# A change to a kernel

A Trainium2 kernel in raw Bass. Each change is traced through the code before it is run; then its result is given, and at the end why.

## The inputs

From the reference program:

~~~python
kernel_name = 'mk_gnn_preln_d1_gnn_r8_ac0864'
_drawn_inputs = setup_inputs
def setup_inputs(seed: int=0):
    np.random.seed(seed)
    _w = jnp.asarray
    def _rec_inputs():
        import jax
        import jax.numpy as jnp
        _gk = jax.random.key(seed)
        x = -0.0005121 + 1.001 * jax.random.normal(jax.random.fold_in(_gk, 1), (12500, 64), jnp.float32)
        src = jax.random.randint(jax.random.fold_in(_gk, 2), (200000,), 0, 12500, jnp.int32)
        dst = jnp.minimum((12500 * jax.random.uniform(jax.random.fold_in(_gk, 3), (200000,)) ** 2.0).astype(jnp.int32), 99999)
        _o = jnp.argsort(dst, stable=True)
        src = src[_o]
        dst = dst[_o]
        return (x, src, dst)
    x, src, dst = _rec_inputs()
    def _L0_gnn_setup():
        import jax, jax.numpy as jnp
        import numpy as np
        N_NODES = 6250
        N_EDGES = 100000
        D_FEAT = 64
        D_HID = 128
        key = jax.random.key(seed)
        k_hid, k_w1, k_w2, k_src, k_dst = jax.random.split(key, 5)
        hid = jax.random.normal(k_hid, (N_NODES, D_FEAT), dtype=jnp.float32)
        W1 = jax.random.normal(k_w1, (2 * D_FEAT, D_HID), dtype=jnp.float32) * (1.0 / np.sqrt(2 * D_FEAT))
        b1 = jnp.zeros((D_HID,), dtype=jnp.float32)
        W2 = jax.random.normal(k_w2, (D_HID, D_FEAT), dtype=jnp.float32) * (1.0 / np.sqrt(D_HID))
        b2 = jnp.zeros((D_FEAT,), dtype=jnp.float32)
        src_idx = jax.random.randint(k_src, (N_EDGES,), 0, N_NODES, dtype=jnp.int64 if jax.config.jax_enable_x64 else jnp.int32)
        dst_idx = jax.random.randint(k_dst, (N_EDGES,), 0, N_NODES, dtype=jnp.int64 if jax.config.jax_enable_x64 else jnp.int32)
        return {'hid': hid, 'W1': W1, 'b1': b1, 'W2': W2, 'b2': b2, 'src_idx': src_idx, 'dst_idx': dst_idx}
    _L0_gnn_all = _L0_gnn_setup()
    _L0_gnn_in = {k: v for k, v in _L0_gnn_all.items() if k in ('W1', 'b1', 'W2', 'b2')}
    del _L0_gnn_all
    return {'x': x, 'src': src, 'dst': dst, 'L0_gnn_W1': _L0_gnn_in['W1'], 'L0_gnn_b1': _L0_gnn_in['b1'], 'L0_gnn_W2': _L0_gnn_in['W2'], 'L0_gnn_b2': _L0_gnn_in['b2']}
def setup_inputs(seed=0):
    import zlib
    import numpy as np
    out = dict(_drawn_inputs(seed))
    spreads = {'L0_gnn_b1': (0.0, 0.1), 'L0_gnn_b2': (0.0, 0.1)}
    factors = {}
    for name, (base, spread) in spreads.items():
        noise = np.random.default_rng([zlib.crc32(name.encode()), seed]).standard_normal(out[name].shape)
        drawn = base * np.exp(spread * noise) if base else spread * noise
        out[name] = jnp.asarray(drawn.astype(out[name].dtype))
    for name, factor in factors.items():
        out[name] = (out[name] * factor).astype(out[name].dtype)
    return out
~~~

## The kernel

This version passes the check below. Parts that the changes do not touch are left out, as marked.

~~~python
from contextlib import ExitStack
import concourse.bass as bass
from concourse import mybir
F32 = mybir.dt.float32
BF16 = mybir.dt.bfloat16
I32 = mybir.dt.int32
ALU = mybir.AluOpType
ACT = mybir.ActivationFunctionType
AX = mybir.AxisListType
NODES, FEAT, HID, EDGES = 12500, 64, 128, 200000
EPS = 1e-5
NP = 125
NT = NODES // NP
GT = 10
GROUPS = NT // GT
SPLIT = 112
XT = 20
LOADS = NT // XT
GC = GT * FEAT
WIN = 128
QE = 512
QUADS = -(-EDGES // QE)
FULL = EDGES // QE
REST = EDGES - FULL * QE
CHUNKS = -(-EDGES // 128)
QT = -(-QUADS // 128)
RING = 12
PAD = 65535
MOST = NODES // WIN + 2
ACOLS = 12800
LEAD = 9
MEMBERS = 4
BT = 4
BATCHES = NT // BT
STORES = (0, 6, 12, 18, 23, BATCHES)
PLACES = RING * 4 * HID // (BT * FEAT)
POOL_BATCHES = 4
EARLY = 4
LAG = 3
CENTRED, HS, STAGES = 4, 3, 3
def gnn_kernel(nc, x, src, dst, W1, b1, W2, b2, out):
    p_table = nc.dram_tensor("p_table", [NODES, HID], F32).ap()
    q_table = nc.dram_tensor("q_table", [NODES + WIN, HID], F32).ap()
    ctx = ExitStack()
    with ctx:
        def sb(name, shape, dt=F32):
            return ctx.enter_context(nc.sbuf_tensor(name, shape, dt))
        def sem(name):
            return ctx.enter_context(nc.semaphore(name))
        def sems(names):
            return [sem(n) for n in names.split()]
        ident = sb("ident", [128, 128])
# ... lines 53 to 55 left out
        w1 = sb("w1", [128, 2, 2, HID])
        b1_all = sb("b1_all", [NP, HID])
        w2 = sb("w2", [HID, 128])
        b2_all = sb("b2_all", [NP, FEAT])
        xs = sb("xs", [NP, NT, FEAT])
        area = sb("area", [128, ACOLS])
        count = area[0:1, :]
        def of_area(rows, at, k, cols, **dims):
            return area[0:rows, at + k * cols:at + (k + 1) * cols].rearrange("p (a b) -> p a b", **dims)
        hs = [of_area(NP, 0, k, GC, a=GT) for k in range(HS)]
        ht = [of_area(128, HS * GC, n, NP * GT // 2, a=GT // 2) for n in range(GROUPS)]
        stage = [of_area(NP, HS * GC + NT * NP // 2, k, GT * HID, a=GT) for k in range(STAGES)]
        mean = sb("mean", [NP, NT])
        total = sb("total", [NP, NT])
        stats = sb("stats", [NP, 2, 3, GT])
        eps = sb("eps", [NP, 1])
        acc = sb("acc", [128, ACOLS])
        NE = QT * QE
# ... lines 74 to 79 left out
        spans_i = sb("spans_i", [1, QT * 128], I32)
# ... lines 81 to 87 left out
        g = sb("g", [128, RING, 4 * HID])
        qw = sb("qw", [WIN, RING, HID])
        rows = g[:, :, :].rearrange("p k c -> p (k c)")
        b2_any = rows[0:NP, :].rearrange("p (b t f) -> p b t f", t=BT, f=FEAT)
        centred = [rows[0:NP, k * GC:(k + 1) * GC].rearrange("p (t f) -> p t f", t=GT) for k in range(CENTRED)]
        windows_of = g[0:1, 1, :].bitcast(I32)
        member = sb("member", [128, MEMBERS, 4, WIN])
# ... lines 95 to 97 left out
        spread = sb("spread", [WIN, 2, 4, 128])
        z = sb("z", [128, 2, 4 * HID])
        r = sb("r", [128, 2, 4 * HID])
        count_t = sb("count_t", [NP, NT])
        most, inverse, any_edge = mean, total, b1_all[:, 0:NT]
        zeros = spread[:, 1, 3, :]
        real = r[:, 0, :]
        bank = [ctx.enter_context(nc.psum_tensor(f"bank{i}", [128, 512], F32)) for i in range(8)]
        z_bank, u_bank, t_bank = bank[0:2], bank[2:4], [bank[4 + k][:, :].bitcast(BF16) for k in (0, 1)]
        c_bank = bank[6:8]
        h_bank, rows_bank = bank[0:2], [bank[2:5], bank[5:8]]
        rows_ready, rows_in, rows_used, w_loaded, m_made, m_copied, m_turned, m_spread, q_spread, z_made, r_made, \
            u_made, u_added, item_done, all_added = sems(
                "rows_ready rows_in rows_used w_loaded m_made m_copied m_turned m_spread q_spread z_made r_made "
                "u_made u_added item_done all_added")
        high_done, real_done, span_done, span_psum, span_done_i, widest_done, windows_shifted, windows_counted = sems(
            "high_done real_done span_done span_psum span_done_i widest_done windows_shifted windows_counted")
        eps_there = sem("eps_there")
        consts, pads, w1_zero, zeroed, w_in, b1_in, w2_in, b2_in, src_in, dst_in, q_pad = sems(
            "consts pads w1_zero zeroed w_in b1_in w2_in b2_in src_in dst_in q_pad")
# ... lines 118 to 124 left out
        all_out = [32 * len(range(k, GROUPS, STAGES)) for k in range(STAGES)]
        q_all_out = [32 * len(range((k - GROUPS) % STAGES, GROUPS, STAGES)) for k in range(STAGES)]
        u_zero, count_zero = sems("u_zero count_zero")
        idx_ready, member_done, member16_done, t_psum, c_psum, spread_done, zq_done, z_done, r_done, u_psum, u_done, \
            c_done = sems("idx_ready member_done member16_done t_psum c_psum spread_done zq_done z_done r_done u_psum "
                          "u_done c_done")
        gathered = [sem(f"gathered{k}") for k in range(RING)]
        window_in = [sem(f"window_in{k}") for k in range(RING)]
        count_in, any_done, most_done, inverse_done, b2_first, b2_scaled, b2_added, o_psum, res_done, out_done = sems(
            "count_in any_done most_done inverse_done b2_first b2_scaled b2_added o_psum res_done out_done")
        block = ctx.enter_context(nc.Block())
        x_v = x.rearrange("(p t) f -> p t f", t=NT)
        out_v = out.rearrange("(p t) f -> p t f", t=NT)
        p_v = p_table.rearrange("(p t) h -> p t h", t=NT)
        q_v = q_table[0:NODES, :].rearrange("(p t) h -> p t h", t=NT)
        def columns_of(table, t):
            return table[:, QE * t:QE * (t + 1)].rearrange("e (q c) -> e c q", c=4)
# ... lines 142 to 145 left out
        def rounds(eng, first, last, step):
            whole = (last - first) // RING
            with eng.Fori(0, whole) as i:
                for j in range(first, first + RING):
                    step(i * RING + j, j % RING, i + j // RING)
            for n in range(first + whole * RING, last):
                step(n, n % RING, n // RING)
        def chunks_of(n):
            return CHUNKS - 4 * n if isinstance(n, int) and n == QUADS - 1 else 4
        def if_one_window(eng, fast, general):
            eng.wait_ge(widest_done, 1)
            most_nodes = eng.value_load(widest[0:1, 0:1], min_val=0, max_val=NODES - 1)
            with eng.If(most_nodes < WIN):
                fast()
            with eng.Else():
                general()
        def window_start(eng, low_n, j):
            return nc.s_assert_within(eng.snap(low_n + j * WIN), 0, NODES - 1, skip_runtime_bounds_check_because=
                                      "the quad's windows start at or below its largest dst")
# ... lines 165 to 167 left out
        def items(eng, per_quad, per_window, after=None):
            count_items = eng.alloc_register("items")
            eng.reg_mov(count_items, 1)
            eng.wait_ge(windows_counted, 1)
            with eng.Fori(0, QUADS) as n:
                if per_quad:
                    per_quad(n)
                quad_windows = eng.value_load(windows_of[0:1, bass.ds(n, 1)], min_val=0, max_val=MOST)
                with eng.Fori(0, quad_windows) as j:
                    per_window(n, j, eng.snap(count_items))
                    eng.reg_add(count_items, count_items, 1)
                if after:
                    after(n)
            return eng.snap(count_items)
        def done(n):
            return n + (1 + RING)
        @block.sync
        def _(sp):
# ... lines 186 to 221 left out
            def fast():
                rounds(sp, 0, QUADS, load_window)
                sp.wait_ge(c_done, done(QUADS - 1))
            def general():
                def load_general(n, j, m):
                    low_n = sp.value_load(base_i[0:1, bass.ds(n, 1)], min_val=0, max_val=NODES - 1)
                    at = window_start(sp, low_n, j)
                    sp.wait_ge(item_done, m)
                    sp.dma_start(qw[:, 0, :], q_table[bass.ds(at, WIN), :]).then_inc(w_loaded, 16)
                items(sp, None, load_general)
                sp.wait_ge(all_added, 1)
            if_one_window(sp, fast, general)
            sp.dma_start(count_t[:, :], count[:, 0:NODES].rearrange("o (p t) -> o p t", t=NT)).then_inc(count_in, 16)
            for b, end in zip(STORES, STORES[1:]):
                s = slice(BT * b, BT * end)
                sp.wait_ge(res_done, BT * end)
                sp.dma_start(out_v[0:SPLIT, s, :], xs[0:SPLIT, s, :]).then_inc(out_done, 16)
                sp.dma_start(out_v[SPLIT:NP, s, :], xs[SPLIT:NP, s, :]).then_inc(out_done, 16)
            sp.wait_ge(out_done, 32 * (len(STORES) - 1))
        @block.gpsimd
        def _(pool):
            nc.gpsimd.memset(src_i[:, QT - 1, :], 0).then_inc(pads, 1)
            nc.gpsimd.memset(dst_i[:, QT - 1, :], PAD).then_inc(pads, 1)
            nc.gpsimd.memset(w1[:, :, :, :], 0.0).then_inc(w1_zero, 1)
            nc.gpsimd.memset(w2[:, :], 0.0).then_inc(w1_zero, 1)
            nc.gpsimd.memset(eps[:, :], EPS).then_inc(eps_there, 1)
            nc.gpsimd.memset(ident[:, :], 0.0).then_inc(consts, 1)
            pool.wait_ge(consts, 1)
            nc.gpsimd.affine_select(out=ident[:, :], in_=ident[:, :], compare_op=ALU.not_equal, fill=1.0,
                                    base=0, pattern=[[-1, 128]], channel_multiplier=1).then_inc(consts, 1)
            pool.wait_ge(consts, 2)
            nc.gpsimd.tensor_copy(ident16[:, :], ident[:, :]).then_inc(consts, 1)
            nc.gpsimd.iota(columns[:, :], pattern=[[1, WIN]], base=0, channel_multiplier=0,
                           allow_small_or_imprecise_dtypes=True).then_inc(consts, 1)
# ... lines 256 to 278 left out
            def gather(n, k, use):
                ready = pool.to_reg(n + 1)
                pool.wait_ge(p_out[0], all_out[0])
                pool.wait_ge(idx_ready, ready)
                for j in range(chunks_of(n)):
                    nc.gpsimd.indirect_dma_start(
                        out=g[:, k, j * HID:(j + 1) * HID], out_offset=None, in_=p_table,
                        in_offset=bass.IndirectOffsetOnAxis(ap=idx[:, k, j:j + 1], axis=0)).then_inc(gathered[k], 16)
            def general():
                first_rows_in(pool)
                def gather_general(n):
# ... lines 290 to 292 left out
                    for j in range(4):
                        nc.gpsimd.indirect_dma_start(
                            out=g[:, 0, j * HID:(j + 1) * HID], out_offset=None, in_=p_table,
                            in_offset=bass.IndirectOffsetOnAxis(ap=idx[:, 0, j:j + 1], axis=0)).then_inc(rows_in, 16)
                with pool.Fori(0, QUADS) as n:
                    gather_general(n)
            for n in range(RING):
                gather(n, n, 0)
            if_one_window(pool, lambda: rounds(pool, RING, QUADS, gather), general)
            pool.wait_ge(b2_in, 16)
            pool.wait_ge(any_done, 1)
            for b in range(BATCHES):
                s = slice(BT * b, BT * (b + 1))
                if b < POOL_BATCHES:
                    nc.gpsimd.tensor_tensor(b2_any[:, b], any_edge[:, s].unsqueeze(2).to_broadcast([NP, BT, FEAT]),
                                            b2_all[:, :].unsqueeze(1).to_broadcast([NP, BT, FEAT]),
                                            ALU.mult).then_inc(b2_first, 1)
                    pool.wait_ge(b2_first, b + 1)
                else:
                    pool.wait_ge(b2_scaled, BT * (b - POOL_BATCHES + 1))
                nc.gpsimd.tensor_tensor(xs[:, s, :], xs[:, s, :], b2_any[:, b % PLACES], ALU.add).then_inc(b2_added, 1)
        @block.scalar
        def _(act):
            nc.scalar.preload_act_table(ACT.Sqrt)
            act.dma_start(b1_all[:, :], b1.rearrange("(o h) -> o h", o=1).to_broadcast([NP, HID])).then_inc(b1_in, 16)
            act.dma_start(b2_all[:, :], b2.rearrange("(o f) -> o f", o=1).to_broadcast([NP, FEAT])).then_inc(b2_in, 16)
            act.wait_ge(w1_zero, 2)
            for half in (0, 1):
                act.dma_start(w1[FEAT * half:FEAT * (half + 1), half, :, :],
                              W1.rearrange("(a f) h -> f a h", a=2)).then_inc(w_in, 16)
            act.dma_start(w2[:, 0:FEAT], W2).then_inc(w2_in, 16)
            def root_of(n):
                act.wait_ge(ss_done, n + 1)
                nc.scalar.activation(stats[:, n % 2, 1, :], stats[:, n % 2, 0, :], ACT.Sqrt, bias=eps[:, :],
                                     scale=1.0 / FEAT).then_inc(std_done, 1)
            def ht_of(n):
                act.wait_ge(ht_psum, n + 1)
# ... lines 330 to 353 left out
            for n in range(RING):
                nc.scalar.copy(idx[:, n, :], src_e[:, n * 4:n * 4 + 4]).then_inc(idx_ready, 1)
            act.wait_ge(base_psum, 1)
            nc.scalar.copy(base[:, :], bank[0][:, :]).then_inc(base_done, 1)
            act.wait_ge(dst_table, QT)
            act.wait_ge(zeroed, 1)
            nc.scalar.copy(acc[:, :], zeros[:, 0:1].to_broadcast([128, ACOLS])).then_inc(u_zero, 1)
            for credit in (member16_done, spread_done, r_done):
                act.sem_inc(credit, RING)
            def indices_of(n, k):
                act.wait_ge(z_done, done(n - RING))
                nc.scalar.copy(idx[:, k, :], src_e[:, bass.ds(n * 4, 4)]).then_inc(idx_ready, 1)
            def spread_of(n, k, use):
                act.wait_ge(t_psum, done(n))
                act.wait_ge(zq_done, done(n - 2))
                w = 128 * chunks_of(n)
                nc.scalar.copy(spread[:, k % 2, :, :].rearrange("p c e -> p (c e)")[:, 0:w],
                               t_bank[k % 2][:, 0:w]).then_inc(spread_done, 1)
            def relu(n, k, use):
                w = HID * chunks_of(n)
                act.wait_ge(z_done, done(n))
                act.wait_ge(u_psum, done(n - 2))
                nc.scalar.activation(r[:, k % 2, 0:w], z[:, k % 2, 0:w], ACT.Relu).then_inc(r_done, 1)
            def member16_of(n, k, use):
                act.wait_ge(member_done, done(n))
                act.wait_ge(u_psum, done(n - MEMBERS))
                c = chunks_of(n)
                nc.scalar.copy(member16[:, k % MEMBERS, 0:c, :], member[:, k % MEMBERS, 0:c, :]).then_inc(member16_done, 1)
            def quads(n, k, use):
                here = isinstance(n, int)
                if not here or RING <= n + LEAD < QUADS:
                    indices_of(n + LEAD, (k + LEAD) % RING)
                if here and n == 2:
                    act.wait_ge(q_pad, 16)
                    act.wait_ge(count_zero, 16)
                if not here or 1 <= n <= QUADS:
                    spread_of(n - 1, (k - 1) % RING, 0)
                if not here or 2 <= n <= QUADS + 1:
                    relu(n - 2, (k - 2) % RING, 0)
                if not here or n < QUADS:
                    member16_of(n, k, 0)
            def fast():
                for n in range(LAG):
                    quads(n, n, 0)
                rounds(act, LAG, QUADS - LEAD, quads)
                for n in range(QUADS - LEAD, QUADS + LAG):
                    quads(n, n % RING, n // RING)
            def general():
# ... lines 402 to 405 left out
                def window_general(n, j, m):
                    act.wait_ge(m_made, m)
                    nc.scalar.copy(member16[:, 0, :, :], member[:, 0, :, :]).then_inc(m_copied, 1)
                    act.wait_ge(m_turned, m)
                    nc.scalar.copy(spread[:, 0, :, :].rearrange("p c e -> p (c e)"), t_bank[0][:, 0:512])\
                        .then_inc(m_spread, 1)
                    act.wait_ge(z_made, m)
                    nc.scalar.activation(r[:, 0, :], z[:, 0, :], ACT.Relu).then_inc(r_made, 1)
                items(act, indices_general, window_general)
            if_one_window(act, fast, general)
            act.wait_ge(b2_in, 16)
            act.wait_ge(any_done, 1)
            for t in range(BT * POOL_BATCHES, NT):
                if t % BT == 0 and t >= BT * PLACES:
                    act.wait_ge(b2_added, t // BT - PLACES + 1)
                nc.scalar.activation(b2_any[:, t // BT % PLACES, t % BT, :], b2_all[:, :], ACT.Copy,
                                     scale=any_edge[:, t:t + 1]).then_inc(b2_scaled, 1)
        @block.vector
        def _(dve):
            def mean_of(n):
                s = slice(n * GT, (n + 1) * GT)
                dve.wait_ge(x_in[n * GT // XT], 32)
                nc.vector.tensor_reduce(total[:, s], xs[:, s, :], AX.X, ALU.add).then_inc(total_done, 1)
                dve.wait_ge(total_done, n + 1)
                nc.vector.tensor_scalar(mean[:, s], total[:, s], 1.0 / FEAT, None, ALU.mult).then_inc(mean_done, 1)
# ... lines 431 to 443 left out
            def rel_of(t):
                dve.wait_ge(dst_psum, t + 1)
                w = base[:, 128 * t:128 * (t + 1)].rearrange("e (o q) -> e o q", o=1)
                nc.vector.tensor_tensor(columns_of(rel_e, t), tile_of(bank[t % 2]), w.to_broadcast([128, 4, 128]),
                                        ALU.subtract).then_inc(dst_table, 1)
# ... lines 449 to 485 left out
            for n in range(GROUPS):
# ... lines 487 to 492 left out
                for m, t, w in parts(GT):
                    nc.vector.tensor_tensor(stage[k][:, t:t + w, :],
                                            rows_bank[n % 2][m][0:NP, 0:HID * w].rearrange("p (t h) -> p t h", t=w),
                                            b1_all[:, :].unsqueeze(1).to_broadcast([NP, w, HID]),
                                            ALU.add).then_inc(q_staged, 1)
                if n < QT:
                    rel_of(n)
            for credit in (member_done, z_done, u_done, c_done):
                dve.sem_inc(credit, RING)
            def members_of(n, k, use):
                dve.wait_ge(u_psum, done(n - MEMBERS))
                dve.wait_ge(member16_done, done(n - MEMBERS))
                for j in range(chunks_of(n)):
                    last = nc.vector.tensor_scalar(member[:, k % MEMBERS, j, :], columns[:, :],
                                                   rel_e[:, bass.ds(n * 4 + j, 1)], None, ALU.is_equal)
                last.then_inc(member_done, 1)
            def add_rows(n, k, use):
                w = HID * chunks_of(n)
                dve.wait_ge(zq_done, done(n))
                dve.wait_ge(gathered[k], use * 64 + 16 * chunks_of(n))
                dve.wait_ge(r_done, done(n - 2))
                nc.vector.tensor_tensor(z[:, k % 2, 0:w], z_bank[k % 2][:, 0:w], g[:, k, 0:w],
                                        ALU.add).then_inc(z_done, 1)
            def window_of(n, of):
                at = dve.value_load(base_i[0:1, bass.ds(n, 1)], min_val=0, max_val=NODES - 1)
                return of[:, bass.ds(at, WIN)]
            def add_counts(n, k, use):
                c = window_of(n, count)
                dve.wait_ge(c_psum, done(n))
                dve.wait_ge(c_done, done(n - 1))
                nc.vector.tensor_tensor(c, c, c_bank[k % 2][0:1, 0:WIN], ALU.add).then_inc(c_done, 1)
            def add_sums(n, k, use):
                u = window_of(n, acc)
                dve.wait_ge(u_psum, done(n))
                dve.wait_ge(u_done, done(n - 1))
                nc.vector.tensor_tensor(u, u, u_bank[k % 2][:, 0:WIN], ALU.add).then_inc(u_done, 1)
            def scales():
                dve.wait_ge(count_in, 16)
                nc.vector.tensor_scalar(any_edge[:, :], count_t[:, :], 1.0, None, ALU.min).then_inc(any_done, 1)
                nc.vector.tensor_scalar(most[:, :], count_t[:, :], 1.0, None, ALU.max).then_inc(most_done, 1)
                dve.wait_ge(most_done, 1)
                nc.vector.reciprocal(inverse[:, :], most[:, :]).then_inc(inverse_done, 1)
            def quads(n, k, use):
                here = isinstance(n, int)
                if not here or n < QUADS:
                    members_of(n, k, 0)
                if here and n == 1:
                    dve.wait_ge(count_zero, 16)
                if not here or 1 <= n <= QUADS:
                    add_counts(n - 1, (k - 1) % RING, 0)
                if not here or 2 <= n <= QUADS + 1:
                    add_rows(n - 2, (k - 2) % RING, use - (1 if k < 2 else 0))
                if here and n == QUADS + 1:
                    scales()
                if here and n == 3:
                    dve.wait_ge(u_zero, 1)
                if not here or n >= 3:
                    add_sums(n - 3, (k - 3) % RING, 0)
            def fast():
                for n in range(LAG):
                    quads(n, n, 0)
                rounds(dve, LAG, QUADS - LEAD, quads)
                for n in range(QUADS - LEAD, QUADS + LAG):
                    quads(n, n % RING, n // RING)
            def general():
# ... lines 558 to 568 left out
                def window_general(n, j, m):
                    low_n = dve.value_load(base_i[0:1, bass.ds(n, 1)], min_val=0, max_val=NODES - 1)
                    at = window_start(dve, low_n, j)
                    u, c = acc[:, bass.ds(at, WIN)], count[:, bass.ds(at, WIN)]
                    gathers = dve.to_reg((n + 1) * 64)
                    dve.wait_ge(item_done, m)
                    for k in range(4):
                        last = nc.vector.tensor_scalar(member[:, 0, k, :], columns[:, :], shift[:, bass.ds(j, 1)],
                                                       rel_e[:, bass.ds(n * 4 + k, 1)], ALU.add, ALU.is_equal)
                    last.then_inc(m_made, 1)
                    dve.wait_ge(q_spread, m)
                    dve.wait_ge(rows_in, gathers)
                    nc.vector.tensor_tensor(z[:, 0, :], z_bank[0][:, :], g[:, 0, :], ALU.add).then_inc(z_made, 1)
                    dve.wait_ge(u_made, m)
                    nc.vector.tensor_tensor(u, u, u_bank[0][:, 0:WIN], ALU.add).then_inc(u_added, 1)
                    dve.wait_ge(u_added, m)
                    nc.vector.tensor_tensor(c, c, c_bank[0][0:1, 0:WIN], ALU.add).then_inc(item_done, 1)
                def quad_done(n):
                    dve.sem_inc(rows_used, 1)
                dve.wait_ge(item_done, items(dve, None, window_general, quad_done))
                dve.sem_inc(all_added, 1)
                scales()
            if_one_window(dve, fast, general)
            dve.wait_ge(inverse_done, 1)
            for b in range(BATCHES):
                dve.wait_ge(o_psum, b + 1)
                dve.wait_ge(b2_added, b + 1)
                for t in range(BT * b, BT * (b + 1)):
                    nc.vector.scalar_tensor_tensor(xs[:, t, :], bank[b % 8][0:NP, 128 * (t % BT):128 * (t % BT) + FEAT],
                                                   inverse[:, t:t + 1], xs[:, t, :],
                                                   ALU.mult, ALU.add).then_inc(res_done, 1)
        @block.tensor
        def _(pe):
            def transposed(table, t, to, psum):
                for c in range(4):
                    last = nc.tensor.transpose(to[:, 128 * c:128 * (c + 1)], table[:, t, 128 * c:128 * (c + 1)],
                                               ident[:, :])
                last.then_inc(psum, 1)
# ... lines 607 to 649 left out
            for n in range(GROUPS):
# ... lines 651 to 655 left out
                if n < QT:
                    if n < 2:
                        pe.wait_ge(*((base_done, 1), (span_done_i, 1))[n])
                    else:
                        pe.wait_ge(dst_table, n - 1)
                    transposed(dst_f, n, bank[n % 2], dst_psum)
            pe.wait_ge(q_staged, 3 * GROUPS)
            for credit in (t_psum, c_psum, zq_done, u_psum):
                pe.sem_inc(credit, RING)
            def spread_q(n, k, use):
                pe.wait_ge(spread_done, done(n))
                pe.wait_ge(window_in[k], use * 16 + 16)
                pe.wait_ge(z_done, done(n - 2))
                for j in range(chunks_of(n)):
                    last = nc.tensor.matmul(z_bank[k % 2][:, HID * j:HID * (j + 1)], spread[:, k % 2, j, :],
                                            qw[:, k, :], start=True, stop=True)
                last.then_inc(zq_done, 1)
            def sum_edges(n, k, use):
                pe.wait_ge(r_done, done(n))
                pe.wait_ge(u_done, done(n - 2))
                sums = u_bank[k % 2]
                chunks = chunks_of(n)
                for c in range(chunks):
                    last = nc.tensor.matmul(sums[:, 0:WIN], r[:, k % 2, HID * c:HID * (c + 1)],
                                            member[:, k % MEMBERS, c, :], start=c == 0, stop=c == chunks - 1)
                last.then_inc(u_psum, 1)
            def transpose_members(n, k, use):
                pe.wait_ge(member16_done, done(n))
                pe.wait_ge(spread_done, done(n - 2))
                for c in range(chunks_of(n)):
                    last = nc.tensor.transpose(t_bank[k % 2][:, 128 * c:128 * (c + 1)], member16[:, k % MEMBERS, c, :],
                                               ident16[:, :])
                last.then_inc(t_psum, 1)
                pe.wait_ge(c_done, done(n - 2))
                for c in range(chunks_of(n)):
                    last = nc.tensor.matmul(c_bank[k % 2][0:1, 0:WIN], ones16[:, :], member16[:, k % MEMBERS, c, :],
                                            start=c == 0, stop=c == chunks_of(n) - 1)
                last.then_inc(c_psum, 1)
            def quads(n, k, use):
                here = isinstance(n, int)
                if not here or 1 <= n <= QUADS:
                    spread_q(n - 1, (k - 1) % RING, use - (0 if k else 1))
                if not here or 2 <= n <= QUADS + 1:
                    sum_edges(n - 2, (k - 2) % RING, 0)
                if not here or n < QUADS:
                    transpose_members(n, k, 0)
            def fast():
                for n in range(LAG):
                    quads(n, n, 0)
                rounds(pe, LAG, QUADS - LEAD, quads)
                for n in range(QUADS - LEAD, QUADS + LAG):
                    quads(n, n % RING, n // RING)
                pe.wait_ge(u_done, done(QUADS - 1))
                pe.wait_ge(c_done, done(QUADS - 1))
            def general():
                def window_general(n, j, m):
                    loads = pe.to_reg(m * 16)
                    pe.wait_ge(m_copied, m)
                    for c in range(4):
                        last = nc.tensor.transpose(t_bank[0][:, 128 * c:128 * (c + 1)], member16[:, 0, c, :],
                                                   ident16[:, :])
                    last.then_inc(m_turned, 1)
                    pe.wait_ge(m_spread, m)
                    pe.wait_ge(w_loaded, loads)
                    for c in range(4):
                        last = nc.tensor.matmul(z_bank[0][:, HID * c:HID * (c + 1)], spread[:, 0, c, :], qw[:, 0, :],
                                                start=True, stop=True)
                    last.then_inc(q_spread, 1)
                    pe.wait_ge(r_made, m)
                    for c in range(4):
                        nc.tensor.matmul(u_bank[0][:, 0:WIN], r[:, 0, HID * c:HID * (c + 1)], member[:, 0, c, :],
                                         start=c == 0, stop=c == 3)
                    for c in range(4):
                        last = nc.tensor.matmul(c_bank[0][0:1, 0:WIN], ones16[:, :], member16[:, 0, c, :],
                                                start=c == 0, stop=c == 3)
                    last.then_inc(u_made, 1)
                items(pe, None, window_general)
                pe.wait_ge(all_added, 1)
            if_one_window(pe, fast, general)
            pe.wait_ge(w2_in, 16)
            for b in range(BATCHES):
                if b >= 8:
                    pe.wait_ge(res_done, BT * (b - 7))
                for t in range(BT):
                    node = slice(BT * b + t, BT * b + t + (NP - 1) * NT + 1, NT)
                    last = nc.tensor.matmul(bank[b % 8][0:NP, 128 * t:128 * (t + 1)], acc[:, node], w2[:, :],
                                            start=True, stop=True)
                last.then_inc(o_psum, 1)
_INS = ["x", "src", "dst", "L0_gnn_W1", "L0_gnn_b1", "L0_gnn_W2", "L0_gnn_b2"]
def kernel(**inputs):
# ... lines 746 to 751 left out
    for name in _INS:
        a = _np.ascontiguousarray(inputs[name])
        arrays[f"in_{name}_dram"] = a
        args.append(nc.dram_tensor(f"in_{name}_dram", a.shape, _mybir.dt.from_np(a.dtype), kind="ExternalInput").ap())
    out = nc.dram_tensor("out_0_dram", [NODES, FEAT], F32, kind="ExternalOutput").ap()
# ... lines 757 to 760 left out
~~~

## The check

Each version is built for the chip and then run in the instruction-level simulator with its race detector on. The run must end, and the outputs must be finite and agree with the reference within bounds. A version can fail by a data race, a semaphore race, a deadlock, NaN or inf, wrong values, a read of memory that it has not written, or a refusal by the build. The simulator fills memory that was never written with NaN and refuses most reads of bytes that still belong to an earlier tile. The race detector takes semaphore waits and drains, with what follows from them, as order. Queue order serves between TensorE's matmuls and transposes, except in the row-tile case below; on another engine it does not order a compute instruction's write after an earlier compute instruction's read, whatever the distance. It also counts as data races, when nothing orders them, two engines on one PSUM bank and 32-partition quadrant, reads included; two matmuls from different row tiles of one tiling mode into one bank and quadrant; and two Pool instructions in which different Q7 cores both read or both write the same 16 partitions, the cores being counted from each operand's start partition. A wait on an engine's compute instruction covers its earlier compute instructions. Most reads of SBUF or PSUM bytes last written under another tensor's name are refused, padding included.

## Change 1, to the kernel above

~~~diff
--- before.py
+++ after.py
@@ -33,10 +33,9 @@
 BT = 4
 BATCHES = NT // BT
 STORES = (0, 6, 12, 18, 23, BATCHES)
-PLACES = RING * 4 * HID // (BT * FEAT)
-POOL_BATCHES = 4
+SHARED = tuple(range(1, 22, 2))
 EARLY = 4
-LAG = 3
+LAG = 4
 CENTRED, HS, STAGES = 4, 3, 3
 def gnn_kernel(nc, x, src, dst, W1, b1, W2, b2, out):
     p_table = nc.dram_tensor("p_table", [NODES, HID], F32).ap()
@@ -56,7 +55,7 @@
         w1 = sb("w1", [128, 2, 2, HID])
         b1_all = sb("b1_all", [NP, HID])
         w2 = sb("w2", [HID, 128])
-        b2_all = sb("b2_all", [NP, FEAT])
+        b2_row = sb("b2_row", [1, 128])
         xs = sb("xs", [NP, NT, FEAT])
         area = sb("area", [128, ACOLS])
         count = area[0:1, :]
@@ -88,7 +87,7 @@
         g = sb("g", [128, RING, 4 * HID])
         qw = sb("qw", [WIN, RING, HID])
         rows = g[:, :, :].rearrange("p k c -> p (k c)")
-        b2_any = rows[0:NP, :].rearrange("p (b t f) -> p b t f", t=BT, f=FEAT)
+        scaled = rows[0:NP, :].rearrange("p (b t f) -> p b t f", t=BT, f=FEAT)
         centred = [rows[0:NP, k * GC:(k + 1) * GC].rearrange("p (t f) -> p t f", t=GT) for k in range(CENTRED)]
         windows_of = g[0:1, 1, :].bitcast(I32)
         member = sb("member", [128, MEMBERS, 4, WIN])
@@ -98,8 +97,10 @@
         spread = sb("spread", [WIN, 2, 4, 128])
         z = sb("z", [128, 2, 4 * HID])
         r = sb("r", [128, 2, 4 * HID])
-        count_t = sb("count_t", [NP, NT])
-        most, inverse, any_edge = mean, total, b1_all[:, 0:NT]
+        most, inverse = mean, total
+        count_t = b1_all[:, 0:NT]
+        sums_u = w1[:, 0, :, :]
+        sums_c = spans_i.bitcast(F32)[:, :].rearrange("o (k w) -> o k w", w=WIN)
         zeros = spread[:, 1, 3, :]
         real = r[:, 0, :]
         bank = [ctx.enter_context(nc.psum_tensor(f"bank{i}", [128, 512], F32)) for i in range(8)]
@@ -107,9 +108,9 @@
         c_bank = bank[6:8]
         h_bank, rows_bank = bank[0:2], [bank[2:5], bank[5:8]]
         rows_ready, rows_in, rows_used, w_loaded, m_made, m_copied, m_turned, m_spread, q_spread, z_made, r_made, \
-            u_made, u_added, item_done, all_added = sems(
+            u_made, u_moved, c_moved, v_made, v_added, item_done, all_added = sems(
                 "rows_ready rows_in rows_used w_loaded m_made m_copied m_turned m_spread q_spread z_made r_made "
-                "u_made u_added item_done all_added")
+                "u_made u_moved c_moved v_made v_added item_done all_added")
         high_done, real_done, span_done, span_psum, span_done_i, widest_done, windows_shifted, windows_counted = sems(
             "high_done real_done span_done span_psum span_done_i widest_done windows_shifted windows_counted")
         eps_there = sem("eps_there")
@@ -125,13 +126,14 @@
         all_out = [32 * len(range(k, GROUPS, STAGES)) for k in range(STAGES)]
         q_all_out = [32 * len(range((k - GROUPS) % STAGES, GROUPS, STAGES)) for k in range(STAGES)]
         u_zero, count_zero = sems("u_zero count_zero")
-        idx_ready, member_done, member16_done, t_psum, c_psum, spread_done, zq_done, z_done, r_done, u_psum, u_done, \
-            c_done = sems("idx_ready member_done member16_done t_psum c_psum spread_done zq_done z_done r_done u_psum "
-                          "u_done c_done")
+        idx_ready, member_done, member16_done, t_psum, c_psum, spread_done, zq_done, z_done, r_done, u_psum, v_psum, \
+            v_done, c_done, c_copied, u_copied = sems(
+                "idx_ready member_done member16_done t_psum c_psum spread_done zq_done z_done r_done u_psum v_psum "
+                "v_done c_done c_copied u_copied")
         gathered = [sem(f"gathered{k}") for k in range(RING)]
         window_in = [sem(f"window_in{k}") for k in range(RING)]
-        count_in, any_done, most_done, inverse_done, b2_first, b2_scaled, b2_added, o_psum, res_done, out_done = sems(
-            "count_in any_done most_done inverse_done b2_first b2_scaled b2_added o_psum res_done out_done")
+        b2_zero, count_in, most_done, inverse_done, o_psum, scaled_done, added_done, res_done, out_done = sems(
+            "b2_zero count_in most_done inverse_done o_psum scaled_done added_done res_done out_done")
         block = ctx.enter_context(nc.Block())
         x_v = x.rearrange("(p t) f -> p t f", t=NT)
         out_v = out.rearrange("(p t) f -> p t f", t=NT)
@@ -179,6 +181,8 @@
                 if after:
                     after(n)
             return eng.snap(count_items)
+        def shared(b):
+            return sum(k < b for k in SHARED)
         def done(n):
             return n + (1 + RING)
         @block.sync
@@ -234,7 +238,8 @@
             sp.dma_start(count_t[:, :], count[:, 0:NODES].rearrange("o (p t) -> o p t", t=NT)).then_inc(count_in, 16)
             for b, end in zip(STORES, STORES[1:]):
                 s = slice(BT * b, BT * end)
-                sp.wait_ge(res_done, BT * end)
+                sp.wait_ge(res_done, BT * (end - shared(end)))
+                sp.wait_ge(added_done, shared(end))
                 sp.dma_start(out_v[0:SPLIT, s, :], xs[0:SPLIT, s, :]).then_inc(out_done, 16)
                 sp.dma_start(out_v[SPLIT:NP, s, :], xs[SPLIT:NP, s, :]).then_inc(out_done, 16)
             sp.wait_ge(out_done, 32 * (len(STORES) - 1))
@@ -244,6 +249,7 @@
             nc.gpsimd.memset(dst_i[:, QT - 1, :], PAD).then_inc(pads, 1)
             nc.gpsimd.memset(w1[:, :, :, :], 0.0).then_inc(w1_zero, 1)
             nc.gpsimd.memset(w2[:, :], 0.0).then_inc(w1_zero, 1)
+            nc.gpsimd.memset(b2_row[:, :], 0.0).then_inc(b2_zero, 1)
             nc.gpsimd.memset(eps[:, :], EPS).then_inc(eps_there, 1)
             nc.gpsimd.memset(ident[:, :], 0.0).then_inc(consts, 1)
             pool.wait_ge(consts, 1)
@@ -299,28 +305,21 @@
             for n in range(RING):
                 gather(n, n, 0)
             if_one_window(pool, lambda: rounds(pool, RING, QUADS, gather), general)
-            pool.wait_ge(b2_in, 16)
-            pool.wait_ge(any_done, 1)
-            for b in range(BATCHES):
+            for m, b in enumerate(SHARED):
                 s = slice(BT * b, BT * (b + 1))
-                if b < POOL_BATCHES:
-                    nc.gpsimd.tensor_tensor(b2_any[:, b], any_edge[:, s].unsqueeze(2).to_broadcast([NP, BT, FEAT]),
-                                            b2_all[:, :].unsqueeze(1).to_broadcast([NP, BT, FEAT]),
-                                            ALU.mult).then_inc(b2_first, 1)
-                    pool.wait_ge(b2_first, b + 1)
-                else:
-                    pool.wait_ge(b2_scaled, BT * (b - POOL_BATCHES + 1))
-                nc.gpsimd.tensor_tensor(xs[:, s, :], xs[:, s, :], b2_any[:, b % PLACES], ALU.add).then_inc(b2_added, 1)
+                pool.wait_ge(scaled_done, BT * (m + 1))
+                nc.gpsimd.tensor_tensor(xs[:, s, :], xs[:, s, :], scaled[:, m], ALU.add).then_inc(added_done, 1)
         @block.scalar
         def _(act):
             nc.scalar.preload_act_table(ACT.Sqrt)
             act.dma_start(b1_all[:, :], b1.rearrange("(o h) -> o h", o=1).to_broadcast([NP, HID])).then_inc(b1_in, 16)
-            act.dma_start(b2_all[:, :], b2.rearrange("(o f) -> o f", o=1).to_broadcast([NP, FEAT])).then_inc(b2_in, 16)
             act.wait_ge(w1_zero, 2)
             for half in (0, 1):
                 act.dma_start(w1[FEAT * half:FEAT * (half + 1), half, :, :],
                               W1.rearrange("(a f) h -> f a h", a=2)).then_inc(w_in, 16)
             act.dma_start(w2[:, 0:FEAT], W2).then_inc(w2_in, 16)
+            act.wait_ge(b2_zero, 1)
+            act.dma_start(b2_row[:, 0:FEAT], b2.rearrange("(o f) -> o f", o=1)).then_inc(b2_in, 16)
             def root_of(n):
                 act.wait_ge(ss_done, n + 1)
                 nc.scalar.activation(stats[:, n % 2, 1, :], stats[:, n % 2, 0, :], ACT.Sqrt, bias=eps[:, :],
@@ -358,7 +357,7 @@
             act.wait_ge(dst_table, QT)
             act.wait_ge(zeroed, 1)
             nc.scalar.copy(acc[:, :], zeros[:, 0:1].to_broadcast([128, ACOLS])).then_inc(u_zero, 1)
-            for credit in (member16_done, spread_done, r_done):
+            for credit in (member16_done, spread_done, r_done, c_copied, u_copied):
                 act.sem_inc(credit, RING)
             def indices_of(n, k):
                 act.wait_ge(z_done, done(n - RING))
@@ -369,6 +368,15 @@
                 w = 128 * chunks_of(n)
                 nc.scalar.copy(spread[:, k % 2, :, :].rearrange("p c e -> p (c e)")[:, 0:w],
                                t_bank[k % 2][:, 0:w]).then_inc(spread_done, 1)
+            def copy_counts(n, k, use):
+                act.wait_ge(c_psum, done(n))
+                act.wait_ge(v_psum, done(n - 4))
+                act.wait_ge(c_done, done(n - 4))
+                nc.scalar.copy(sums_c[:, k % 4, :], c_bank[k % 2][0:1, 0:WIN]).then_inc(c_copied, 1)
+            def copy_sums(n, k, use):
+                act.wait_ge(u_psum, done(n))
+                act.wait_ge(v_psum, done(n - 2))
+                nc.scalar.copy(sums_u[:, k % 2, :], u_bank[k % 2][:, 0:WIN]).then_inc(u_copied, 1)
             def relu(n, k, use):
                 w = HID * chunks_of(n)
                 act.wait_ge(z_done, done(n))
@@ -388,6 +396,13 @@
                     act.wait_ge(count_zero, 16)
                 if not here or 1 <= n <= QUADS:
                     spread_of(n - 1, (k - 1) % RING, 0)
+                if here and n == 1:
+                    act.wait_ge(span_done_i, 1)
+                    act.wait_ge(widest_done, 1)
+                if not here or 1 <= n <= QUADS:
+                    copy_counts(n - 1, (k - 1) % RING, 0)
+                if not here or 3 <= n <= QUADS + 2:
+                    copy_sums(n - 3, (k - 3) % RING, 0)
                 if not here or 2 <= n <= QUADS + 1:
                     relu(n - 2, (k - 2) % RING, 0)
                 if not here or n < QUADS:
@@ -411,15 +426,17 @@
                         .then_inc(m_spread, 1)
                     act.wait_ge(z_made, m)
                     nc.scalar.activation(r[:, 0, :], z[:, 0, :], ACT.Relu).then_inc(r_made, 1)
+                    act.wait_ge(u_made, m)
+                    nc.scalar.copy(sums_u[:, 0, :], u_bank[0][:, 0:WIN]).then_inc(u_moved, 1)
+                    nc.scalar.copy(sums_c[:, 0, :], c_bank[0][0:1, 0:WIN]).then_inc(c_moved, 1)
                 items(act, indices_general, window_general)
             if_one_window(act, fast, general)
-            act.wait_ge(b2_in, 16)
-            act.wait_ge(any_done, 1)
-            for t in range(BT * POOL_BATCHES, NT):
-                if t % BT == 0 and t >= BT * PLACES:
-                    act.wait_ge(b2_added, t // BT - PLACES + 1)
-                nc.scalar.activation(b2_any[:, t // BT % PLACES, t % BT, :], b2_all[:, :], ACT.Copy,
-                                     scale=any_edge[:, t:t + 1]).then_inc(b2_scaled, 1)
+            act.wait_ge(inverse_done, 1)
+            for m, b in enumerate(SHARED):
+                act.wait_ge(o_psum, b + 1)
+                for t in range(BT):
+                    nc.scalar.activation(scaled[:, m, t, :], bank[b % 8][0:NP, 128 * t:128 * t + FEAT], ACT.Copy,
+                                         scale=inverse[:, BT * b + t:BT * b + t + 1]).then_inc(scaled_done, 1)
         @block.vector
         def _(dve):
             def mean_of(n):
@@ -497,7 +514,7 @@
                                             ALU.add).then_inc(q_staged, 1)
                 if n < QT:
                     rel_of(n)
-            for credit in (member_done, z_done, u_done, c_done):
+            for credit in (member_done, z_done, v_done, c_done):
                 dve.sem_inc(credit, RING)
             def members_of(n, k, use):
                 dve.wait_ge(u_psum, done(n - MEMBERS))
@@ -518,17 +535,16 @@
                 return of[:, bass.ds(at, WIN)]
             def add_counts(n, k, use):
                 c = window_of(n, count)
-                dve.wait_ge(c_psum, done(n))
+                dve.wait_ge(c_copied, done(n))
                 dve.wait_ge(c_done, done(n - 1))
-                nc.vector.tensor_tensor(c, c, c_bank[k % 2][0:1, 0:WIN], ALU.add).then_inc(c_done, 1)
-            def add_sums(n, k, use):
-                u = window_of(n, acc)
-                dve.wait_ge(u_psum, done(n))
-                dve.wait_ge(u_done, done(n - 1))
-                nc.vector.tensor_tensor(u, u, u_bank[k % 2][:, 0:WIN], ALU.add).then_inc(u_done, 1)
+                nc.vector.tensor_tensor(c, c, sums_c[:, k % 4, :], ALU.add).then_inc(c_done, 1)
+            def add_products(n, k, use):
+                v = window_of(n, acc)
+                dve.wait_ge(v_psum, done(n))
+                dve.wait_ge(v_done, done(n - 1))
+                nc.vector.tensor_tensor(v, v, u_bank[k % 2][:, 2 * WIN:3 * WIN], ALU.add).then_inc(v_done, 1)
             def scales():
                 dve.wait_ge(count_in, 16)
-                nc.vector.tensor_scalar(any_edge[:, :], count_t[:, :], 1.0, None, ALU.min).then_inc(any_done, 1)
                 nc.vector.tensor_scalar(most[:, :], count_t[:, :], 1.0, None, ALU.max).then_inc(most_done, 1)
                 dve.wait_ge(most_done, 1)
                 nc.vector.reciprocal(inverse[:, :], most[:, :]).then_inc(inverse_done, 1)
@@ -544,10 +560,10 @@
                     add_rows(n - 2, (k - 2) % RING, use - (1 if k < 2 else 0))
                 if here and n == QUADS + 1:
                     scales()
-                if here and n == 3:
+                if here and n == 4:
                     dve.wait_ge(u_zero, 1)
-                if not here or n >= 3:
-                    add_sums(n - 3, (k - 3) % RING, 0)
+                if not here or n >= 4:
+                    add_products(n - 4, (k - 4) % RING, 0)
             def fast():
                 for n in range(LAG):
                     quads(n, n, 0)
@@ -569,7 +585,7 @@
                 def window_general(n, j, m):
                     low_n = dve.value_load(base_i[0:1, bass.ds(n, 1)], min_val=0, max_val=NODES - 1)
                     at = window_start(dve, low_n, j)
-                    u, c = acc[:, bass.ds(at, WIN)], count[:, bass.ds(at, WIN)]
+                    v, c = acc[:, bass.ds(at, WIN)], count[:, bass.ds(at, WIN)]
                     gathers = dve.to_reg((n + 1) * 64)
                     dve.wait_ge(item_done, m)
                     for k in range(4):
@@ -579,10 +595,10 @@
                     dve.wait_ge(q_spread, m)
                     dve.wait_ge(rows_in, gathers)
                     nc.vector.tensor_tensor(z[:, 0, :], z_bank[0][:, :], g[:, 0, :], ALU.add).then_inc(z_made, 1)
-                    dve.wait_ge(u_made, m)
-                    nc.vector.tensor_tensor(u, u, u_bank[0][:, 0:WIN], ALU.add).then_inc(u_added, 1)
-                    dve.wait_ge(u_added, m)
-                    nc.vector.tensor_tensor(c, c, c_bank[0][0:1, 0:WIN], ALU.add).then_inc(item_done, 1)
+                    dve.wait_ge(v_made, m)
+                    nc.vector.tensor_tensor(v, v, u_bank[0][:, 2 * WIN:3 * WIN], ALU.add).then_inc(v_added, 1)
+                    dve.wait_ge(v_added, m)
+                    nc.vector.tensor_tensor(c, c, sums_c[:, 0, :], ALU.add).then_inc(item_done, 1)
                 def quad_done(n):
                     dve.sem_inc(rows_used, 1)
                 dve.wait_ge(item_done, items(dve, None, window_general, quad_done))
@@ -591,8 +607,9 @@
             if_one_window(dve, fast, general)
             dve.wait_ge(inverse_done, 1)
             for b in range(BATCHES):
+                if b in SHARED:
+                    continue
                 dve.wait_ge(o_psum, b + 1)
-                dve.wait_ge(b2_added, b + 1)
                 for t in range(BT * b, BT * (b + 1)):
                     nc.vector.scalar_tensor_tensor(xs[:, t, :], bank[b % 8][0:NP, 128 * (t % BT):128 * (t % BT) + FEAT],
                                                    inverse[:, t:t + 1], xs[:, t, :],
@@ -659,8 +676,10 @@
                     else:
                         pe.wait_ge(dst_table, n - 1)
                     transposed(dst_f, n, bank[n % 2], dst_psum)
+            pe.wait_ge(w2_in, 16)
+            pe.wait_ge(b2_in, 16)
             pe.wait_ge(q_staged, 3 * GROUPS)
-            for credit in (t_psum, c_psum, zq_done, u_psum):
+            for credit in (t_psum, c_psum, zq_done, u_psum, v_psum):
                 pe.sem_inc(credit, RING)
             def spread_q(n, k, use):
                 pe.wait_ge(spread_done, done(n))
@@ -672,7 +691,7 @@
                 last.then_inc(zq_done, 1)
             def sum_edges(n, k, use):
                 pe.wait_ge(r_done, done(n))
-                pe.wait_ge(u_done, done(n - 2))
+                pe.wait_ge(v_done, done(n - 2))
                 sums = u_bank[k % 2]
                 chunks = chunks_of(n)
                 for c in range(chunks):
@@ -686,11 +705,18 @@
                     last = nc.tensor.transpose(t_bank[k % 2][:, 128 * c:128 * (c + 1)], member16[:, k % MEMBERS, c, :],
                                                ident16[:, :])
                 last.then_inc(t_psum, 1)
-                pe.wait_ge(c_done, done(n - 2))
+                pe.wait_ge(c_copied, done(n - 2))
                 for c in range(chunks_of(n)):
                     last = nc.tensor.matmul(c_bank[k % 2][0:1, 0:WIN], ones16[:, :], member16[:, k % MEMBERS, c, :],
                                             start=c == 0, stop=c == chunks_of(n) - 1)
                 last.then_inc(c_psum, 1)
+            def products_of(k, of_sums, of_counts):
+                nc.tensor.matmul(u_bank[k][:, 2 * WIN:3 * WIN], w2[:, :], of_sums, start=True, stop=False)
+                return nc.tensor.matmul(u_bank[k][:, 2 * WIN:3 * WIN], b2_row[:, :], of_counts, start=False, stop=True)
+            def products_w2(n, k, use):
+                pe.wait_ge(u_copied, done(n))
+                pe.wait_ge(c_copied, done(n))
+                products_of(k % 2, sums_u[:, k % 2, :], sums_c[:, k % 4, :]).then_inc(v_psum, 1)
             def quads(n, k, use):
                 here = isinstance(n, int)
                 if not here or 1 <= n <= QUADS:
@@ -699,13 +725,15 @@
                     sum_edges(n - 2, (k - 2) % RING, 0)
                 if not here or n < QUADS:
                     transpose_members(n, k, 0)
+                if not here or 3 <= n <= QUADS + 2:
+                    products_w2(n - 3, (k - 3) % RING, 0)
             def fast():
                 for n in range(LAG):
                     quads(n, n, 0)
                 rounds(pe, LAG, QUADS - LEAD, quads)
                 for n in range(QUADS - LEAD, QUADS + LAG):
                     quads(n, n % RING, n // RING)
-                pe.wait_ge(u_done, done(QUADS - 1))
+                pe.wait_ge(v_done, done(QUADS - 1))
                 pe.wait_ge(c_done, done(QUADS - 1))
             def general():
                 def window_general(n, j, m):
@@ -729,17 +757,21 @@
                         last = nc.tensor.matmul(c_bank[0][0:1, 0:WIN], ones16[:, :], member16[:, 0, c, :],
                                                 start=c == 0, stop=c == 3)
                     last.then_inc(u_made, 1)
+                    pe.wait_ge(u_moved, m)
+                    pe.wait_ge(c_moved, m)
+                    products_of(0, sums_u[:, 0, :], sums_c[:, 0, :]).then_inc(v_made, 1)
                 items(pe, None, window_general)
                 pe.wait_ge(all_added, 1)
             if_one_window(pe, fast, general)
-            pe.wait_ge(w2_in, 16)
             for b in range(BATCHES):
                 if b >= 8:
-                    pe.wait_ge(res_done, BT * (b - 7))
+                    if b - 8 in SHARED:
+                        pe.wait_ge(scaled_done, BT * shared(b - 7))
+                    else:
+                        pe.wait_ge(res_done, BT * (b - 7 - shared(b - 7)))
                 for t in range(BT):
                     node = slice(BT * b + t, BT * b + t + (NP - 1) * NT + 1, NT)
-                    last = nc.tensor.matmul(bank[b % 8][0:NP, 128 * t:128 * (t + 1)], acc[:, node], w2[:, :],
-                                            start=True, stop=True)
+                    last = nc.tensor.transpose(bank[b % 8][0:NP, 128 * t:128 * (t + 1)], acc[:, node], ident[:, :])
                 last.then_inc(o_psum, 1)
 _INS = ["x", "src", "dst", "L0_gnn_W1", "L0_gnn_b1", "L0_gnn_W2", "L0_gnn_b2"]
 def kernel(**inputs):
~~~

### Trace

1. Hunks, in order.
- Constants: `SHARED` = 1,3,…,21 (11 batches) replaces `PLACES`; `LAG` 4.
- `b2_row` [1,128] replaces `b2_all`; `scaled` views `g`; `count_t` aliases `b1_all`, `sums_u` aliases `w1[:, 0]`, `sums_c` aliases `spans_i`.
- New semaphores; `shared(b)`.
- SP: stores wait on `res_done` and `added_done`.
- Pool: memset of `b2_row`; tail adds `scaled` into `xs`.
- ACT: `b2` load, credits, `copy_counts`, `copy_sums`, tail scaling out of `bank[b % 8]`.
- DVE: `add_counts` reads `sums_c`; `add_products` reads `u_bank[...][:, 256:384]`; tail skips shared batches.
- PE: `products_w2`, changed waits, tail transposes.
- The general branch is mirrored.

2. Numbers. QUADS = 391, QT = 4, CHUNKS = 1563, the last quad has 3 chunks, BATCHES = 25, `done(n)` = n+13. Each credited semaphore holds 12 and reaches n+13 after quad n. `c_copied`, `u_copied`, `v_psum`, `v_done` all get their credit. `spans_i` is [1,512], so `sums_c` has 4 slots of 128, matching `k % 4`; RING = 12 divides by 2 and 4, so slots follow n across rounds. A quad of 512 sorted edges near the sparse end spans about 512/8 = 64 nodes (density 200000/(2·12500) = 8 per node), so the fast path runs.

3. Loop edges. Steps 0–3 are unrolled; `rounds(…, 4, 382)` gives whole = 378 // 12 = 31, steps 4–375, then 376–381 and 382–394 as ints. `not here` steps have n ≥ 4, so `add_products(n - 4)` starts at quad 0 and `products_w2(n - 3)` at step 3 (quad 0). Step 394 gives `add_products(390)`; step 393 gives the last `copy_sums` and `products_w2`. `use` is `i + j // RING` = n // 12, unchanged in meaning.

4. The `u_zero` wait. DVE's `quads` has `if here and n == 4: dve.wait_ge(u_zero, 1)`. Before the change the step was 3 with LAG = 3: `range(3)` gives 0–2 and step 3 lay inside `rounds`, where n = `i * RING + j` is a register value and `here` is false. So the wait was never emitted there either, and it is not emitted now. Does another line order ACT's zeroing of `acc` before the first add? ACT issues the `acc` copy, then `copy_sums(0)` increments `u_copied`; a wait on that compute instruction covers the engine's earlier compute instructions. PE waits `u_copied ≥ 13`, raises `v_psum` to 13, and `add_products(0)` waits on it. The chain orders it.

5. Deadlock. PE step n: `spread_q(n-1)`, `sum_edges(n-2)` (needs `r_done` n-2, `v_done` n-4), transposes n, counts n (needs `c_copied` n-2), products n-3 (needs `u_copied` n-3). ACT step n: indices, spread n-1, `copy_counts(n-1)` (needs `v_psum` n-5, PE step n-2), `copy_sums(n-3)` (needs `u_psum` n-3, PE step n-1), relu n-2, member16 n. DVE step n: members n, `add_counts(n-1)` (ACT step n), `add_rows(n-2)`, `add_products(n-4)` (needs PE step n-1). ACT step n's `copy_counts` needs PE steps no later than n-1 and, through `c_done` n-5, DVE step n-4, ahead of relu n-2, which needs DVE step n's `add_rows`; that follows `add_counts(n-1)`, already fed. PE's `sum_edges(n-2)` needs the end of DVE step n, which needs nothing from PE step n. No cycle. At step 392, `scales()` waits `count_in`; SP needs `c_done` 403, raised in DVE step 391.

6. `u_bank[q % 2]` for quad q. Order: `sum_edges(q)` writes 0:128 after `v_done` q-2; `copy_sums(q)` reads after `u_psum` q; products write 256:384 after `u_copied` q; `add_products(q)` reads after `v_psum` q; `sum_edges(q+2)` waits `v_done` q. One engine at a time on the bank. `start=True` in products clears the bank's bits after the sums group has closed, and the second matmul accumulates on bits just set over 128 partitions.

7. `c_bank` and `sums_c`. The count matmul n waits `c_copied` n-2, the only reader now. `copy_counts(n)` overwrites slot n % 4 after `v_psum` n-4 and `c_done` n-4, both readers. `sums_u` slot waits `v_psum` n-2. First overwrite of `spans_i`: `span_done_i` and `widest_done` are waited at n == 1, which is unrolled; the readers of `spans_i` are left out. `w1`'s last readers are PE matmuls before the credits, covered by `u_psum` 13.

8. Row tiles. The second product matmul has `b2_row` [1,128] and `sums_c` [1,128]: K = 1 at partition 0, tile row 0, following a K = 128 matmul into the same bank. The Trainium skill's "PSUM — Partial Sum Buffer" forbids different row tiles of one tiling mode on one bank together; both start at row 0 and differ in mode, so the check's rule is not met. Both operands are fp32, partition 0; `b2_row` is memset (`b2_zero`), loaded, and PE waits `b2_in` 16.

9. Values. Products give `w2ᵀ·U + b2 ⊗ count`, shape [128,128], rows 64–127 zero from the memsets. `acc` holds features × nodes; the transpose of `acc[:, node]` [128,125] gives [125,128], fp32 into an fp32 bank with fp32 `ident`. Times 1/max(count,1) gives mean·W2 + b2 where count ≥ 1 and 0 elsewhere, as before.

10. `count_t` in `b1_all`. SP's DMA follows `c_done` 403, a DVE instruction later than the `q_staged` reads of `b1_all`. Written and read under the name `b1_all`.

11. Tail banks. PE waits `v_done` and `c_done` 403. Bank 6/7's last reader is `copy_counts(390)`, covered via `c_done`; banks 4/5 via `spread_done` waits; banks 0/1 via `r_done`; banks 2/3 via `v_done`. Reuse: b = 8, batch 0 on DVE: shared(1) = 0, `res_done ≥ 4`. b = 9, batch 1 shared: shared(2) = 1, `scaled_done ≥ 4`. b = 10: 4·(3−1) = 8, batches 0 and 2. b = 24: batch 16, 4·(17−8) = 36, nine even batches 0–16. Each bank has one reader per batch.

12. `scaled` in `g`. Slot m uses columns 256m on, up to 2816, never reused. ACT's first write follows `relu(390)`'s wait on `z_done` 403, covering the last read of `g` and, through `gathered`, the gathers. Pool waits `scaled_done` 4(m+1). Pool's add has all operands from partition 0; consecutive adds touch different columns with the same cores. Pool and DVE write disjoint `xs` batches.

13. Stores. end = 6: shared = 3, `res_done` 12, `added_done` 3. end = 23: shared 11, `res_done` 48 (eleven even batches 0–20 plus 22 = 12). end = 25: 56 = 14 DVE batches (adding 23, 24), `added_done` 11. All are reached, each semaphore from one engine.

14. Weighing. No printed line leaves an access unordered, and every count is met. The riskiest new accesses are the product write into the bank holding the sums, closed by `pe.wait_ge(u_copied, done(n))` and `pe.wait_ge(v_done, done(n - 2))`, and the reuse of `spans_i`, closed by the waits at n == 1. The residual risk is the K = 1 matmul and the left-out readers. The version is expected to pass.

Verdict before the run: it passes the check (chance of passing: 77 in 100).

### Result

The version passed the check.

## Why change 1 passed

A near version failed with a data race:

~~~text
PsumBankConflict: PSUM bank conflict (core 0): DVE READ(bank6) and the earlier Activation READ(bank6) both use PSUM bank 6, partitions 0-31, and nothing orders them: the earlier instruction is Activation instruction #86 and engine DVE is only synchronized with Activation instructions through #84.
Prior Instruction I-1410 : ACT TensorCopy wait:S[v_psum]>=9 out=[dt.float32@spans_i_set:[[512, 1], [1, 128]]] in=[dt.float32@bank6_set:[[512, 1], [1, 128]]]  update:S[c_copied]++1
[cut]
~~~

From that version to this one:

~~~diff
--- before.py
+++ after.py
@@ -372,4 +372,5 @@
                 act.wait_ge(c_psum, done(n))
                 act.wait_ge(v_psum, done(n - 4))
+                act.wait_ge(c_done, done(n - 4))
                 nc.scalar.copy(sums_c[:, k % 4, :], c_bank[k % 2][0:1, 0:WIN]).then_inc(c_copied, 1)
             def copy_sums(n, k, use):
@@ -535,7 +536,7 @@
             def add_counts(n, k, use):
                 c = window_of(n, count)
-                dve.wait_ge(c_psum, done(n))
+                dve.wait_ge(c_copied, done(n))
                 dve.wait_ge(c_done, done(n - 1))
-                nc.vector.tensor_tensor(c, c, c_bank[k % 2][0:1, 0:WIN], ALU.add).then_inc(c_done, 1)
+                nc.vector.tensor_tensor(c, c, sums_c[:, k % 4, :], ALU.add).then_inc(c_done, 1)
             def add_products(n, k, use):
                 v = window_of(n, acc)
@@ -598,5 +599,5 @@
                     nc.vector.tensor_tensor(v, v, u_bank[0][:, 2 * WIN:3 * WIN], ALU.add).then_inc(v_added, 1)
                     dve.wait_ge(v_added, m)
-                    nc.vector.tensor_tensor(c, c, c_bank[0][0:1, 0:WIN], ALU.add).then_inc(item_done, 1)
+                    nc.vector.tensor_tensor(c, c, sums_c[:, 0, :], ALU.add).then_inc(item_done, 1)
                 def quad_done(n):
                     dve.sem_inc(rows_used, 1)
@@ -705,5 +706,4 @@
                                                ident16[:, :])
                 last.then_inc(t_psum, 1)
-                pe.wait_ge(c_done, done(n - 2))
                 pe.wait_ge(c_copied, done(n - 2))
                 for c in range(chunks_of(n)):
~~~

The weak spot is `c_bank`, which gains a ScalarE reader in `copy_counts`. In the fast loop of the kernel before the change DVE's `add_counts` was its only reader, bracketed by `c_psum` and PE's `c_done` wait, so its reads and PE's writes were ordered.

The near version kept that DVE read of `c_bank[k % 2]` beside the new copy. Both waited on `c_psum` for the quad, and neither waited on the other's read, so nothing ordered one against the other. The message names the pair: I-1410, the ACT copy from bank6 into `spans_i` that raises `c_copied`, with `v_psum>=9`, which is `done(0 - 4)`, so quad 0; and a DVE read of bank 6, likely `add_counts(0)`.

The deciding rule is in the check, and the Trainium skill's "PSUM — Partial Sum Buffer" agrees: two engines on one bank and quadrant collide, read against read included.

This version removes DVE from the bank in the loop: `add_counts` waits `c_copied` and adds `sums_c[:, k % 4, :]` from SBUF. ACT is the sole reader in the loop, so `pe.wait_ge(c_copied, done(n - 2))` is enough before the bank is rewritten. DVE is now a second reader of the `sums_c` slot, and `act.wait_ge(c_done, done(n - 4))` holds its overwrite.

The data likely take the fast path, leaving the general branch's edit not run. Behaviour on the chip: not run.

The trace in hindsight. Step 7 decided it: `copy_counts` as "the only reader now" of `c_bank`, and both slot waits. Step 14 ranked other accesses as riskier and never named the read-against-read conflict that the near run shows.

Step 13's counts, "eleven even batches 0–20 plus 22" and "14 DVE batches (adding 23, 24)", hold: 0–20 gives 11, plus 22 gives 12, plus two gives 14.

Steps 7 and 14 rested on left-out readers of `spans_i`, step 2's fast path on an estimate. The pass settles the K = 1 matmul and the `spans_i` reuse for the check only.

To carry over. When a change adds a second engine's read of a PSUM bank, list every reader of that bank and quadrant and check that they are ordered against each other, not just against the matmul. If a reader moves to an SBUF copy, check that the copy's overwrite waits for it too.
